# A change to a kernel

A Trainium2 kernel in raw Bass for eight cores. Each change is traced through the code before it is run; then its result is given, and at the end why.

## The inputs

From the reference program:

~~~python
kernel_name = 'mk_conv_seq_d4_conv_nchw512_r2_236206'
~~~

The reference program's inputs, by name, type and shape, before any split over the cores:

~~~text
x: float32 [8, 256, 32, 32]
L0_conv_gn_w: float32 [256]
L0_conv_gn_b: float32 [256]
L0_conv_wq: float32 [256, 256]
L0_conv_bq: float32 [256]
L0_conv_wk: float32 [256, 256]
L0_conv_bk: float32 [256]
L0_conv_wv: float32 [256, 256]
L0_conv_bv: float32 [256]
L0_conv_wp: float32 [256, 256]
L0_conv_bp: float32 [256]
L1_conv_gn_gamma: float32 [256]
L1_conv_gn_beta: float32 [256]
L1_conv_wq: float32 [256, 256]
L1_conv_bq: float32 [256]
L1_conv_wk: float32 [256, 256]
L1_conv_bk: float32 [256]
L1_conv_wv: float32 [256, 256]
L1_conv_bv: float32 [256]
L1_conv_wp: float32 [256, 256]
L1_conv_bp: float32 [256]
L2_conv_Wq: float32 [32, 256]
L2_conv_bq: float32 [32]
L2_conv_Wk: float32 [32, 256]
L2_conv_bk: float32 [32]
L2_conv_Wv: float32 [256, 256]
L2_conv_bv: float32 [256]
L2_conv_gamma: float32 [1]
L3_conv_w_proj: float32 [256, 768]
L3_conv_b_proj: float32 [768]
L3_conv_w_out: float32 [256, 256]
L3_conv_b_out: float32 [256]
~~~

## The kernel

This version passes the check below. Parts that the changes do not touch are left out, as marked.

~~~python
from contextlib import ExitStack
import concourse.bass as bass
from concourse import mybir
F32 = mybir.dt.float32
F32R = mybir.dt.float32r
ALU = mybir.AluOpType
ACT = mybir.ActivationFunctionType
AX_X = mybir.AxisListType.X
CORES = 8
P = 128
C = 256
CT = C // P
N = 1024
NT = N // P
CH = 512
NCH = N // CH
TCH = CH // P
GROUPS = 32
GN_EPS = 1e-6
D = 32
H = 8
HG = P // D
NG = H // HG
ST = 3 * D
SCALE_C = float(C) ** -0.5
SCALE_D = float(D) ** -0.5
DMA = 16
VW = C + 2
BLK = NG * NCH
# ... lines 30 to 32 left out
PAIRS = HG * TCH
SINGLES = NCH * PAIRS
STEP_MAX = SINGLES // NT
LEAD = 4
MAX_FIRST = 4
PV_BANK, DEN_BANK, MAX_BANK = 3, 4, 5
MAX_BANKS = 3
SUM_AT = 4
DIVIDE_AT = 3
DIVIDE_PARTS = 4
ROWS_AT = 4
PROJ_AT = 7
STACKS = [("q", 0, (0,)), ("k", 0, (0,)), ("k", 0, (1,)), ("q", 0, (1,)), ("k", 1, (0, 1)), ("q", 1, (0, 1))]
POOL_STACK = 3
POOL_HEADS = 2
LAG = (2, 2, 3)
SMALL = {}
# ... lines 50 to 56 left out
NS = _at
def build(nc, x, consts, small_dram, w_gn, w2, w3, out):
    ctx = ExitStack()
    with ctx:
        def sb(name, shape, dt=F32):
            return ctx.enter_context(nc.sbuf_tensor(name, shape, dt))
        def sem(name):
            return ctx.enter_context(nc.semaphore(name))
        def sems(name, n):
            return [sem(f"{name}{i}") for i in range(n)]
        banks = ctx.enter_context(nc.psum_tensor("banks", [P, 8, CH], F32))
# ... lines 68 to 72 left out
        PB = 3
# ... lines 74 to 76 left out
        raw = sb("raw", [P, 2, 4, CT, C])
# ... lines 78 to 83 left out
        raw_v2, raw_qk2 = raw2[:, 0:CT * C], raw2[:, CT * C:]
        gamma_wv = raw23[:, RAW3 + RAW2:]
        v_w2 = [sb(f"v_w2_{s}", [P, CT, C], F32R) for s in ("hi", "lo")]
        qk_w2 = [sb(f"qk_w2_{s}", [P, 2, CT, ST], F32R) for s in ("hi", "lo")]
        w_qkv3 = [sb(f"w_qkv3_{s}", [P, 3, CT, C], F32R) for s in ("hi", "lo")]
        out_w = sb("out_w", [P, CT, C])
        small = sb("small", [P, NS])
        ident_mean = sb("ident_mean", [P, 2, P])
        ident, gmean = ident_mean[:, 0, :], ident_mean[:, 1, :]
        ones = sb("ones", [P, D])
        bq_wide = sb("bq_wide", [P, 2, CT, P])
        u_b = sb("u_b", [P, 2, CT])
        o_b = sb("o_b", [P, 3, CT])
        t_b = sb("t_b", [P, 2])
        out_b = sb("out_b", [P, CT])
        def col(l, name):
            at, width = SMALL[l, name]
            return small[:, at:at + width]
        stats = sb("stats", [P, CT, NCH, 6])
        mv = sb("mv", [P, CT, 2])
        gm, dm, vv, ve = (sb(n, [P, CT]) for n in ("gm", "dm", "vv", "ve"))
        neg_half = sb("neg_half", [P, CT])
        neg_one = sb("neg_one", [P, 1])
        neg_scale = sb("neg_scale", [P, 1])
        rstd, gn_s, gn_t = (sb(n, [P, CT]) for n in ("rstd", "gn_s", "gn_t"))
        t_row, row_max, full_max, bias, den, rden = (sb(n, [P, NT]) for n in ("t_row", "row_max", "full_max", "bias", "den", "rden"))
        stacks = [[turned[:, g, 1 - part].rearrange("p (c h) n -> p c h n", c=NCH) for part in range(2)] for g in range(NG)]
        split_at = [a[:, t, :] for a in (u_hi, u_lo) for t in range(CT)]
        split_at += [v.rearrange("p (a j) c -> p a (j c)", a=2)[:, a, :] for v in (v_hi, v_lo) for a in range(2)]
        qk3 = [[(split_at[4 * g + 2 * part], split_at[4 * g + 2 * part + 1]) for part in range(2)] for g in range(NG)]
# ... lines 114 to 124 left out
        consts_loaded, small_loaded, x_loaded = sem("consts_loaded"), sem("small_loaded"), sems("x_loaded", CT)
        wqk_loaded, wvp_loaded, w2_loaded, w3_loaded, out_w_loaded = sems("wqk_loaded", 2), sems("wvp_loaded", 2), sem("w2_loaded"), sem("w3_loaded"), sem("out_w_loaded")
        ones_set, set_for_pool, bq_wide_set = sem("ones_set"), sem("set_for_pool"), sem("bq_wide_set")
        uw_made, vw_made, u_bias_made = (sems(n, 2) for n in ("uw_made", "vw_made", "u_bias_made"))
        uw_hi_done, uw_lo_done, vw_hi_done, vw_lo_done = (sems(n, 2) for n in ("uw_hi_done", "uw_lo_done", "vw_hi_done", "vw_lo_done"))
        u_bias_done, o_bias_made, o_bias_done = (sems(n, 2) for n in ("u_bias_done", "o_bias_made", "o_bias_done"))
        out_b_made, out_b_done = sem("out_b_made"), sem("out_b_done")
        gamma_done, ob2_done = sem("gamma_done"), sem("ob2_done")
        w2_hi, w2_lo, w3_hi, w3_lo = sem("w2_hi"), sem("w2_lo"), sem("w3_hi"), sem("w3_lo")
        chain = sem("chain")
        stats_made = sem("stats_made")
        mv_made, gmean_made, gvar_in, gvar_made, ve_made, rstd_made, norm_made = (
            sems(n, 2) for n in ("mv_made", "gmean_made", "gvar_in", "gvar_made", "ve_made", "rstd_made", "norm_made"))
        h_made = sems("h_made", 2)
        hi_done, lo_done = sems("hi_done", 4), sems("lo_done", 4)
        u_made, u_hi_done, u_lo_done = sems("u_made", 3), sems("u_hi_done", 3), sems("u_lo_done", 3)
        v_made, v_hi_done, v_lo_done, t_made = sems("v_made", 3), sems("v_hi_done", 3), sems("v_lo_done", 3), sems("t_made", 2)
        s_made, bias_set, exp_done, rden_done, p_done = (sems(n, 3) for n in ("s_made", "bias_set", "exp_done", "rden_done", "p_done"))
        turn_made, turned_hi, turned_lo = sems("turn_made", 3), sems("turned_hi", 3), sems("turned_lo", 3)
        acc_made, x_new = sems("acc_made", 3), sems("x_new", 3)
        unit_made, unit_hi, unit_full, unit_lo = sem("unit_made"), sem("unit_hi"), sem("unit_full"), sem("unit_lo")
        stacked, pool_stacked, ones_placed = sems("stacked", len(STACKS)), sem("pool_stacked"), sem("ones_placed")
# ... lines 147 to 151 left out
        inverted, heads_div, proj_made, out_done, stored = (sem(n) for n in ("inverted", "heads_div", "proj_made", "out_done", "stored"))
        def tile(t):
            return slice(t * P, (t + 1) * P)
        def chunk(ch):
            return slice(ch * CH, (ch + 1) * CH)
        def pair(first):
            return banks[:, first:first + 2, :].rearrange("p a n -> p (a n)")
        def value_banks(j2):
            return 4 + 2 * (j2 % 2)
        def turned_half(part, it, half):
            return turned[:, it // TCH, part, half * TCH:(half + 1) * TCH, tile(it % TCH)]
        def turn_bank(half):
            return banks[:, 4 + half, :].rearrange("p (j n) -> p j n", n=P)
        def halves_turned(it, half):
            return NCH * it + half + 1
        VW_BANK = 4
        BIAS_BANK, BIAS = 6, 8
        O_BIAS_BANK = 7
        UNITS = [("q", 0, 0), ("k", 0, 0), ("v", 0, 0), ("v", 0, 1), ("k", 0, 1), ("q", 0, 1),
                 ("q", 1, 0), ("k", 1, 0), ("v", 0, 2), ("v", 0, 3), ("k", 1, 1), ("q", 1, 1)]
        UNIT_BANKS = (0, 1, 6, 7)
        BESIDE = 2
        LATE = 1
        FIRST_BANK = 2
        START3 = [("unit", 2), ("unit", 3), ("unit", 4), ("unit", 5), ("first", 0), ("unit", 6), ("first", 1), ("unit", 7), ("first", 2),
                  ("unit", 8), ("first", 3), ("unit", 9), ("unit", 10)]
        def unit_bank(n):
            return banks[:, UNIT_BANKS[n % len(UNIT_BANKS)], :]
        def qk_before(n):
            return sum(kind != "v" for kind, _, _ in UNITS[:n])
        def unit_whole(k):
            return probs3[PB3 - 1][:, k % HG, :]
        def stack_of(kind, g, ch):
            n = [k == kind and of == g and ch in chunks for k, of, chunks in STACKS].index(True)
            return stacked[n], 3 * DMA * (HG - POOL_HEADS if n == POOL_STACK else HG)
        def unit_index(kind, g, ch):
            return UNITS.index((kind, g, ch))
        RING = []
# ... lines 190 to 193 left out
        def ring(*use):
            n = RING.index(use)
            return n, banks[:, RING_BANK[n], :]
        def ring_before(use):
            return max((n + 1 for n in range(use) if RING_BANK[n] == RING_BANK[use]), default=0)
        def maxima_before(s):
            return min(MAX_FIRST + (STEP_MAX + 2) * s, STEP_MAX * (s + LEAD), (BLK - 1) * SINGLES)
        def maxima_by(s):
            return range(maxima_before(s), maxima_before(s + 1))
        WIDE_FROM = min(s for s in range(STEPS3) if maxima_before(s) == (BLK - 1) * SINGLES) + 1
        four_from = RING.index(("score", WIDE_FROM, 0))
        RING_BANK = [n % RING3 if n < four_from else (MAX_BANK, 0, 1, 2)[(n - four_from) % 4] for n in range(len(RING))]
        def max_bank(c):
            return banks[:, MAX_BANK + c % MAX_BANKS, :]
        def row_bank(n):
            return (ring("rows", n, 0)[1] if n else banks[:, PV_BANK, :])[0:PAIRS, 0:P]
        def proj_bank(t):
            return banks[:, MAX_BANK + 1 + t, :]
        def rows_turned(n):
            return (ring3_full, ring("rows", n, 0)[0] + 1) if n else (rows_made, 1)
        def rows_copied(n):
            return (ring3_free, ring("rows", n, 0)[0] + 1) if n else (rows_done, 1)
        def sum_pairs(s):
            return range((s - SUM_AT) // 2, (s - SUM_AT) // 2 + 1) if s >= SUM_AT and s % 2 == 0 else range(0)
        def stack(eng, n, of_group, done):
            kind, g, chunks = STACKS[n]
            part = "qk".index(kind)
            lo_row, at = (2, 1)[part], slice(chunks[0] * CH, (chunks[-1] + 1) * CH)
            eng.wait_ge(unit_lo, qk_before(unit_index(kind, g, chunks[-1]) + 1))
            for hd in of_group:
                for r in range(3):
                    src = qk3[g][part][r == lo_row][D * hd:D * (hd + 1), at]
                    dst = stacks[g][part][D * r:D * (r + 1), chunks[0]:chunks[-1] + 1, hd, :]
                    src = src.rearrange("p (c n) -> p c n", n=CH)
                    eng.dma_start(dst.bitcast(F32), src.bitcast(F32)).then_inc(done, DMA)
        block = ctx.enter_context(nc.Block())
        @block.sync
        def _(sp):
            sp.dma_start(raw[:, 0, 0:2], w_gn[0][:, 0:2]).then_inc(wqk_loaded[0], DMA)
            sp.dma_start(xa[:, 1, :], x[:, 1, :]).then_inc(x_loaded[1], DMA)
            sp.dma_start(raw[:, 0, 2:4], w_gn[0][:, 2:4]).then_inc(wvp_loaded[0], DMA)
            sp.dma_start(raw[:, 1, 0:2], w_gn[1][:, 0:2]).then_inc(wqk_loaded[1], DMA)
            sp.dma_start(raw[:, 1, 2:4], w_gn[1][:, 2:4]).then_inc(wvp_loaded[1], DMA)
            sp.dma_start(raw2, w2).then_inc(w2_loaded, DMA)
            sp.dma_start(raw3, w3[:, 0:3]).then_inc(w3_loaded, DMA)
            sp.dma_start(out_w[:, :, :], w3[:, 3]).then_inc(out_w_loaded, DMA)
            def place_rows(n):
                sp.wait_ge(*rows_copied(n))
                dst = stacks[n // NCH][0][ST:ST + 1, n % NCH, :, :].rearrange("p h (t q) -> p (h t) q", q=P)
                sp.dma_start(dst.bitcast(F32), max_rows[n % 2].bitcast(F32)).then_inc(rows_placed[n], DMA)
            for n in range(POOL_STACK):
                stack(sp, n, range(HG), stacked[n])
            stack(sp, POOL_STACK, range(POOL_HEADS, HG), stacked[POOL_STACK])
            place_rows(0)
            for n in range(POOL_STACK + 1, len(STACKS)):
                stack(sp, n, range(HG), stacked[n])
            for n in range(1, BLK):
                place_rows(n)
            for ch in range(NCH):
                for t in range(CT):
                    sp.wait_ge(out_done, CT * ch + t + 1)
                    sp.dma_start(out[:, t, chunk(ch)], xa[:, t, chunk(ch)]).then_inc(stored, DMA)
            sp.wait_ge(stored, DMA * NCH * CT)
        @block.tensor
        def _(pe):
            mm = nc.tensor.matmul
            def mm3(dst, lhs, rhs, first, last):
                for n, (i, j) in enumerate(((0, 0), (0, 1), (1, 0))):
                    ins = mm(dst, lhs[i], rhs[j], start=first and n == 0, stop=last and n == 2)
                return ins
            def halves(both, *at):
                return [b[at] for b in both]
            full = slice(0, P)
            h_both, u_both, v_both = (h_hi, h_lo), (u_hi, u_lo), (v_hi, v_lo)
            def make_u_weights(l):
                pe.wait_ge(wqk_loaded[l], DMA)
                if l:
                    pe.wait_ge(exp_done[l - 1], NT)
                for t in range(CT):
                    for m in range(CT):
                        ins = mm(banks[:, 0, t * C:(t + 1) * C], raw[:, l, 0, m, tile(t)], raw[:, l, 1, m, :], start=m == 0, stop=m == CT - 1)
                ins.then_inc(uw_made[l], 1)
            def make_v_weights(l, t):
                if t == 0:
                    pe.wait_ge(wvp_loaded[l], DMA)
                for m in range(CT):
                    mm(banks[:, VW_BANK + t, 0:C], raw[:, l, 2, m, tile(t)], raw[:, l, 3, m, :], start=m == 0, stop=m == CT - 1)
            def make_v_weights_bias(l, t):
                for m in range(CT):
                    ins = mm(banks[:, VW_BANK + t, C:VW], raw[:, l, 0, m, tile(t)], col(l, "bk")[:, m:m + 1].to_broadcast([P, VW - C]), start=m == 0, stop=m == CT - 1)
                ins.then_inc(vw_made[l], 1)
            def make_u_bias(l):
                pe.wait_ge(bq_wide_set, l + 1)
                for t in range(CT):
                    for m in range(CT):
                        mm(banks[:, BIAS_BANK, BIAS + t:BIAS + t + 1], raw[:, l, 1, m, tile(t)], col(l, "bq")[:, m:m + 1], start=m == 0, stop=m == CT - 1)
                for m in range(CT):
                    ins = mm(banks[:, BIAS_BANK, BIAS + CT:BIAS + CT + 1], bq_wide[:, l, m, :], col(l, "bk")[:, m:m + 1], start=m == 0, stop=m == CT - 1)
                ins.then_inc(u_bias_made[l], 1)
            def make_o_bias(l):
                pe.wait_ge(v_lo_done[l], 4)
                for t in range(CT):
                    for m in range(CT):
                        ins = mm(banks[:, O_BIAS_BANK, t:t + 1], raw[:, l, 3, m, tile(t)], col(l, "bv")[:, m:m + 1], start=m == 0, stop=m == CT - 1)
                ins.then_inc(o_bias_made[l], 1)
            def make_out_bias():
                pe.wait_ge(out_w_loaded, DMA)
                pe.wait_ge(v_lo_done[2], 1)
                for t in range(CT):
                    for g in range(NG):
                        ins = mm(banks[:, VW_BANK, t:t + 1], out_w[:, g, tile(t)], col(3, "b")[:, 2 * NG + g:2 * NG + g + 1], start=g == 0, stop=g == NG - 1)
                ins.then_inc(out_b_made, 1)
            def group_mean(l):
                pe.wait_ge(mv_made[l], CT)
                mm(banks[:, 6, 0:CT], gmean, mv[:, :, 0], start=True, stop=True).then_inc(gmean_made[l], 1)
            def group_variance(l):
                pe.wait_ge(gvar_in[l], 1)
                mm(banks[:, 7, 0:CT], gmean, vv[:, :], start=True, stop=True).then_inc(gvar_made[l], 1)
            def convolve_u(l, k):
                which, ch = k % 2, k // 2
                if k == 0:
                    if l < 2:
                        pe.wait_ge(uw_lo_done[l], 1)
                    else:
                        pe.wait_ge(w2_lo, 2)
                        pe.wait_ge(exp_done[l - 1], NT)
                if l < 2:
                    for t in range(CT):
                        pe.wait_ge(hi_done[l], CT * ch + t + 1)
                        for i in range(2):
                            mm(banks[:, k, :], u_w[i][:, t, tile(which)], h_hi[:, t, chunk(ch)], start=t == 0 and i == 0, stop=False)
                    for t in range(CT):
                        pe.wait_ge(lo_done[l], CT * ch + t + 1)
                        ins = mm(banks[:, k, :], u_w[0][:, t, tile(which)], h_lo[:, t, chunk(ch)], start=False, stop=t == CT - 1)
                else:
                    for t in range(CT):
                        pe.wait_ge(lo_done[l], CT * ch + t + 1)
                        ins = mm3(banks[0:ST, k, :], halves(qk_w2, full, which, t), halves(h_both, full, t, chunk(ch)), t == 0, t == CT - 1)
                ins.then_inc(u_made[l], 1)
            def convolve_values(l, j2):
# ... lines 334 to 337 left out
                if j2 == 1 and l:
                    pe.wait_ge(x_new[l - 1], CT * NCH)
                if j2 == 1 and l < 2:
                    pe.wait_ge(u_bias_done[l], 1)
# ... lines 342 to 364 left out
            def turn(l, it):
                pe.wait_ge(p_done[l], it + 1)
                for half in range(NCH):
                    if it == 0:
                        pe.wait_ge(v_lo_done[l], 3)
                    else:
                        pe.wait_ge(turned_lo[l], halves_turned(it - 1, half))
                    for j in range(TCH):
                        ins = nc.tensor.transpose(turn_bank(half)[:, j, :], probs[:, it % PB, tile(half * TCH + j)], ident)
                    ins.then_inc(turn_made[l], 1)
# ... lines 375 to 389 left out
            def attend(l):
                all_keys, early, late = range(NT), range(NT // 2), range(NT // 2, NT)
                if l < 2:
                    for k in range(4):
                        convolve_u(l, k)
                        if l == 0 and k < CT:
                            make_v_weights(0, k)
                            make_v_weights_bias(0, k)
                    convolve_values(l, 0)
                    convolve_values(l, 1)
                else:
                    convolve_u(l, 0)
                    convolve_u(l, 1)
                    convolve_values(l, 0)
                    convolve_values(l, 1)
                    convolve_u(l, 2)
                    convolve_u(l, 3)
                    make_out_bias()
                scores(l, 0)
                scores(l, 1)
                convolve_values(l, 2)
                convolve_values(l, 3)
                for it in range(2, NT):
                    scores(l, it)
                    if l < 2 and it == 2:
                        make_o_bias(l)
                    if it >= LAG[l]:
                        turn(l, it - LAG[l])
                if l < 2:
                    weigh(l, 0, 0, all_keys)
                    turn(l, NT - 2)
                else:
                    weigh(l, 0, 0, early)
                    turn(l, NT - 3)
                    weigh(l, 0, 0, late)
                    turn(l, NT - 2)
                weigh(l, 0, 1, early)
                turn(l, NT - 1)
                weigh(l, 0, 1, late)
                if l < 2:
                    weigh(l, 1, 0, all_keys)
                    weigh(l, 1, 1, all_keys)
            make_u_weights(0)
            pe.wait_ge(consts_loaded, DMA)
            pe.wait_ge(small_loaded, DMA)
            group_mean(0)
            group_variance(0)
            make_u_bias(0)
            attend(0)
            make_u_weights(1)
            group_mean(1)
            make_v_weights(1, 0)
            group_variance(1)
            make_v_weights(1, 1)
            for t in range(CT):
                make_v_weights_bias(1, t)
            make_u_bias(1)
            attend(1)
            attend(2)
            def convolve3(n):
                kind, g, at = UNITS[n]
                dst = unit_bank(n)
                pe.wait_ge(lo_done[3], CT * ((at if kind != "v" else at // 2) + 1))
                if n == 0:
                    pe.wait_ge(w3_lo, 3)
                if BESIDE <= n < 2 * BESIDE:
                    pe.wait_ge(x_new[2], CT + 1 + n - BESIDE)
                if n >= 4:
                    if UNITS[n - 4][0] == "v":
                        pe.wait_ge(unit_hi, n - 3)
                    else:
                        pe.wait_ge(unit_full, qk_before(n - 3))
                if kind == "v":
                    for e in range(2):
                        for t in range(CT):
                            ins = mm3(dst[:, e * C:(e + 1) * C], halves(h_both, full, t, tile(2 * at + e)), halves(w_qkv3, full, 2, t), t == 0, t == CT - 1)
                else:
                    for t in range(CT):
                        ins = mm3(dst, halves(w_qkv3, full, "qk".index(kind), t, tile(g)), halves(h_both, full, t, chunk(at)), t == 0, t == CT - 1)
                ins.then_inc(unit_made, 1)
            def first_maxima(half, t):
                pe.wait_ge(unit_hi, 1 + unit_index("k", 0, half))
                if half or t:
                    pe.wait_ge(first_done, NCH * (half * TCH + t))
                for hd in range(HG):
                    rows = slice(D * hd, D * (hd + 1))
                    ins = mm(banks[:, FIRST_BANK + hd, :], qk3[0][0][0][rows, tile(t)], qk3[0][1][0][rows, chunk(half)], start=True, stop=True)
                    if hd % 2:
                        ins.then_inc(first_made, 1)
# ... lines 479 to 494 left out
            def turn_max3(n):
                pe.wait_ge(head_max_made, n + 1)
                if n:
                    pe.wait_ge(ring3_free, ring_before(ring("rows", n, 0)[0]))
                mm(row_bank(n), head_max[:, n, :], ident, start=True, stop=True).then_inc(rows_turned(n)[0], 1)
# ... lines 500 to 519 left out
            def weigh3(s):
                n, jt = s // NT, s % NT
                pe.wait_ge(ring3_free, ring("score", s, HG - 1)[0] + 1)
                if s == 0:
                    pe.wait_ge(rows_done, 1)
                if jt == 0 and n:
                    pe.wait_ge(pv3_copied, n)
                for hd in range(HG):
                    ins = mm(banks[D * hd:D * (hd + 1), PV_BANK, :], v3[:, jt, (n // NCH * HG + hd) * D:(n // NCH * HG + hd + 1) * D],
                             probs3[s % PB3][:, hd, :], start=jt == 0, stop=jt == NT - 1)
                ins.then_inc(pv3_made, 1)
            def add_denominators(s, first, last):
                for hd in range(HG):
                    ins = mm(banks[D * hd:D * (hd + 1), DEN_BANK, :], ones[:, :], probs3[s % PB3][:, hd, :], start=first, stop=last)
                return ins
            def denominators(k):
                n, at = k // (NT // 2), k % (NT // 2)
                pe.wait_ge(sum3_done, k + 1)
                if at == 0 and n:
                    pe.wait_ge(inverted, (DIVIDE_PARTS - 1) * (n - 1) + 1)
                ins = add_denominators(2 * k, at == 0, at == NT // 2 - 1)
                ins.then_inc(sum3_used, 1)
            def project(ch, t, groups):
                pe.wait_ge(heads_div, groups[-1] * NCH + ch + 1)
                if ch:
                    pe.wait_ge(out_done, t + 1)
                elif t == 0:
                    pe.wait_ge(max3_done, (BLK - 1) * SINGLES)
                for group in groups:
                    ins = mm(proj_bank(t), out_w[:, group, tile(t)], heads[:, group, chunk(ch)], start=group == 0, stop=group == NG - 1)
                if groups[-1] == NG - 1:
                    ins.then_inc(proj_made, 1)
# ... lines 552 to 594 left out
            pe.wait_ge(ring3_free, ring("score", STEPS3 - 1, HG - 1)[0] + 1)
            add_denominators(STEPS3 - 1, False, True).then_inc(den3_made, 1)
            weigh3(STEPS3 - 1)
            for t in range(CT):
                project(1, t, range(1, NG))
        @block.scalar
        def _(act):
            run = nc.scalar.activation
            act.dma_start(xa[:, 0, :], x[:, 0, :]).then_inc(x_loaded[0], DMA)
            act.dma_start(ident_mean[:, :, :], consts).then_inc(consts_loaded, DMA)
            act.dma_start(small[:, :], small_dram).then_inc(small_loaded, DMA)
            def split_u_weights(l):
                act.wait_ge(uw_made[l], 1)
                run(u_w[0].rearrange("p t c -> p (t c)"), banks[:, 0, :], ACT.Copy).then_inc(uw_hi_done[l], 1)
            def split_v_weights(l):
                act.wait_ge(vw_made[l], CT)
                run(v_w[0][:, :, :], banks[:, VW_BANK:VW_BANK + CT, 0:VW], ACT.Copy).then_inc(vw_hi_done[l], 1)
            def normalise(l, ch):
                act.wait_ge(norm_made[l], 1)
                for t in range(CT):
                    run(h_hi[:, t, chunk(ch)], xa[:, t, chunk(ch)], ACT.Identity, bias=gn_t[:, t:t + 1], scale=gn_s[:, t:t + 1]).then_inc(hi_done[l], 1)
            def split_input(l, ch, tiles=range(CT)):
                for t in tiles:
                    act.wait_ge(x_new[l - 1], CT * ch + t + 1)
                    run(h_hi[:, t, chunk(ch)], xa[:, t, chunk(ch)], ACT.Copy).then_inc(hi_done[l], 1)
            def split_u(l, k):
                which, ch = k % 2, k // 2
                act.wait_ge(u_made[l], k + 1)
                if l < 2:
                    if k == 0:
                        act.wait_ge(u_bias_done[l], 1)
                    run(u_hi[:, which, chunk(ch)], banks[:, k, :], ACT.Identity, bias=u_b[:, l, which:which + 1]).then_inc(u_hi_done[l], 1)
                else:
                    run((q2, k2)[which][:, chunk(ch)], banks[0:ST, k, :], ACT.Identity, bias=col(2, ("bq", "bk")[which])[0:ST, :]).then_inc(u_hi_done[l], 1)
            def split_values(l, j2):
                act.wait_ge(v_made[l], j2 + 1)
                first = value_banks(j2)
                run(v_hi[:, 2 * j2:2 * j2 + 2, :], banks[:, first:first + 2, 0:C], ACT.Copy).then_inc(v_hi_done[l], 1)
            def exps(l, it):
                act.wait_ge(bias_set[l], it + 1)
                if it >= PB:
                    act.wait_ge(turn_made[l], halves_turned(it - PB, NCH - 1))
                run(probs[:, it % PB, :], pair(2 * (it % 2)), ACT.Exp, bias=bias[:, it:it + 1], scale=SCALE_C if l < 2 else 1.0,
                    accum_out=den[:, it:it + 1]).then_inc(exp_done[l], 1)
            def split_turned(l, it):
                for half in range(NCH):
                    act.wait_ge(turn_made[l], halves_turned(it, half))
                    run(turned_half(0, it, half), turn_bank(half), ACT.Copy).then_inc(turned_hi[l], 1)
            def attend(l):
                if l < 2:
                    if l:
                        split_v_weights(l)
                    for k in range(4):
                        split_u(l, k)
                        if l == 0 and k == 1:
                            split_v_weights(l)
                    split_values(l, 0)
                    split_values(l, 1)
                else:
                    split_u(l, 0)
                    split_u(l, 1)
                    split_values(l, 0)
                    split_values(l, 1)
                    split_u(l, 2)
                    split_u(l, 3)
                exps(l, 0)
                split_values(l, 2)
                exps(l, 1)
                split_values(l, 3)
                for it in range(2, NT):
                    if it > 2:
                        if it >= LAG[l]:
                            split_turned(l, it - LAG[l])
                        exps(l, it)
                    else:
                        exps(l, it)
                        if it >= LAG[l]:
                            split_turned(l, it - LAG[l])
                for it in range(NT - LAG[l], NT):
                    split_turned(l, it)
            split_u_weights(0)
            normalise(0, 0)
            normalise(0, 1)
            attend(0)
            act.wait_ge(w2_loaded, DMA)
            run(qk_w2[0].rearrange("p a t c -> p (a t c)"), raw_qk2, ACT.Copy).then_inc(w2_hi, 1)
            act.wait_ge(gamma_done, 1)
            run(v_w2[0].rearrange("p t c -> p (t c)"), gamma_wv, ACT.Copy).then_inc(w2_hi, 1)
            split_u_weights(1)
            normalise(1, 0)
            normalise(1, 1)
            attend(1)
            split_input(2, 0)
            act.wait_ge(w3_loaded, DMA)
            for part in range(3):
                run(w_qkv3[0][:, part], raw3[:, part], ACT.Copy).then_inc(w3_hi, 1)
            split_input(2, 1)
            attend(2)
            split_input(3, 0)
            def unit_high(n):
                kind, g, at = UNITS[n]
                act.wait_ge(unit_made, n + 1)
                if kind == "v":
                    run(v3[:, 2 * at:2 * at + 2, :].rearrange("p t c -> p (t c)"), unit_bank(n), ACT.Copy).then_inc(unit_hi, 1)
                else:
                    part = "qk".index(kind)
                    run(qk3[g][part][0][:, chunk(at)], unit_bank(n), ACT.Identity, bias=col(3, "b")[:, part * NG + g:part * NG + g + 1]).then_inc(unit_hi, 1)
            def unit_entire(n):
                kind, g, at = UNITS[n]
                if kind == "v":
                    return
                part, k = "qk".index(kind), qk_before(n)
                if k >= HG:
                    act.wait_ge(unit_lo, k - HG + 1)
                run(unit_whole(k), unit_bank(n), ACT.Identity, bias=col(3, "b")[:, part * NG + g:part * NG + g + 1]).then_inc(unit_full, 1)
            def copy_rows(n):
                act.wait_ge(*rows_turned(n))
                if n >= 2:
                    act.wait_ge(rows_placed[n - 2], DMA)
                run(max_rows[n % 2], row_bank(n), ACT.Copy, scale=-1.0).then_inc(rows_copied(n)[0], 1)
            def exp3(s):
                if s == PB3 - 1:
# ... lines 717 to 724 left out
                for hd in range(HG):
                    use, src = ring("score", s, hd)
                    act.wait_ge(ring3_full, use + 1)
                    run(probs3[s % PB3][:, hd, :], src, ACT.Exp, scale=SCALE_D).then_inc(ring3_free, 1)
            def copy_heads(n):
                act.wait_ge(pv3_made, (n + 1) * NT)
                if n:
                    act.wait_ge(heads_div, n)
                run(heads_raw, banks[:, PV_BANK, :], ACT.Copy).then_inc(pv3_copied, 1)
            for n in range(BESIDE):
                unit_high(n)
# ... lines 736 to 746 left out
                n, jt = s // NT, s % NT
                exp3(s)
                if jt == 0 and n:
                    copy_heads(n - 1)
                if jt == ROWS_AT and n + 1 < BLK:
                    copy_rows(n + 1)
        @block.gpsimd
        def _(pool):
            tt = nc.gpsimd.tensor_tensor
            pool.wait_ge(set_for_pool, 1)
            pool.wait_ge(small_loaded, DMA)
            for l in range(2):
                tt(bq_wide[:, l, :, :], ones[:, 0:1].unsqueeze(2).to_broadcast([P, CT, P]), col(l, "bq").unsqueeze(2).to_broadcast([P, CT, P]),
                   ALU.mult).then_inc(bq_wide_set, 1)
            def attend(l):
                for it in range(NT):
                    pool.wait_ge(exp_done[l], it + 1)
                    tt(rden[:, it:it + 1], den[:, it:it + 1], neg_one[:, :], ALU.pow).then_inc(rden_done[l], 1)
                    pool.wait_ge(rden_done[l], it + 1)
                    tt(probs[:, it % PB, :], probs[:, it % PB, :], rden[:, it:it + 1].to_broadcast([P, N]), ALU.mult).then_inc(p_done[l], 1)
            for l in range(3):
                if l < 2:
                    pool.wait_ge(ve_made[l], 1)
                    tt(rstd[:, :], ve[:, :], neg_half[:, :], ALU.pow).then_inc(rstd_made[l], 1)
                if l == 0:
                    pool.wait_ge(w2_loaded, DMA)
                    tt(gamma_wv, raw_v2, col(2, "gamma").to_broadcast([P, CT * C]), ALU.mult).then_inc(gamma_done, 1)
                attend(l)
            def place_ones(g):
                pool.wait_ge(acc_made[2], CT * (g + 1))
                nc.gpsimd.memset(stacks[g][1][ST:ST + 1, :, :].bitcast(F32), 1.0).then_inc(ones_placed, 1)
                pool.wait_ge(ones_placed, g + 1)
            def unit_low(n):
                kind, g, at = UNITS[n]
                if kind == "v":
                    return
                hi, lo = qk3[g]["qk".index(kind)]
                pool.wait_ge(unit_full, qk_before(n) + 1)
                tt(lo[:, chunk(at)], unit_whole(qk_before(n)), hi[:, chunk(at)].bitcast(F32), ALU.subtract).then_inc(unit_lo, 1)
            place_ones(0)
            for n in range(BESIDE):
                unit_low(n)
            pool.wait_ge(hi_done[3], CT + 1)
            tt(h_lo[:, 0, chunk(1)], xa[:, 0, chunk(1)], h_hi[:, 0, chunk(1)].bitcast(F32), ALU.subtract).then_inc(lo_done[3], 1)
            for n in range(BESIDE, len(UNITS)):
                unit_low(n)
                if UNITS[n] == ("q", 0, 1):
                    stack(pool, POOL_STACK, range(POOL_HEADS), pool_stacked)
            pool.wait_ge(unit_lo, qk_before(len(UNITS)))
            for g in range(1, NG):
                place_ones(g)
            def sum_pair(k):
                pool.wait_ge(ring3_free, ring("score", 2 * k + 1, HG - 1)[0] + 1)
                pool.wait_ge(pv3_made, 2 * k + 1)
                both, other = (probs3[s % PB3].rearrange("p h n -> p (h n)") for s in (2 * k, 2 * k + 1))
                tt(both, both, other, ALU.add).then_inc(sum3_done, 1)
            def divide_heads(n):
                pool.wait_ge(inverted, (DIVIDE_PARTS - 1) * (n + 1))
                pool.wait_ge(pv3_copied, n + 1)
                tt(heads[:, n // NCH, chunk(n % NCH)], heads_raw, rden3[:, :], ALU.mult).then_inc(heads_div, 1)
            for k in range(STEPS3 // 2 - 1):
                sum_pair(k)
                if k % (NT // 2) == 1 and k > 1:
                    divide_heads(k // (NT // 2) - 1)
        @block.vector
        def _(dve):
            tt, ts, stt = nc.vector.tensor_tensor, nc.vector.tensor_scalar, nc.vector.scalar_tensor_tensor
            links = [0]
            def link(ins):
                links[0] += 1
                ins.then_inc(chain, 1)
                dve.wait_ge(chain, links[0])
            nc.vector.memset(neg_half[:, :], -0.5)
            nc.vector.memset(neg_one[:, :], -1.0)
            nc.vector.memset(ones[:, :], 1.0).then_inc(set_for_pool, 1)
            link(nc.vector.memset(neg_scale[:, :], -SCALE_C))
            def statistics(ch, tiles=range(CT)):
                for t in tiles:
                    nc.vector.bn_stats(stats[:, t, ch, :], xa[:, t, chunk(ch)]).then_inc(stats_made, 1)
            def normalise(l):
                dve.wait_ge(stats_made, (l + 1) * CT * NCH)
                for t in range(CT):
                    nc.vector.bn_aggr(mv[:, t, :], stats[:, t, :, :].rearrange("p a s -> p (a s)")).then_inc(mv_made[l], 1)
                dve.wait_ge(gmean_made[l], 1)
                tt(dm[:, :], mv[:, :, 0], banks[:, 6, 0:CT], ALU.subtract).then_inc(chain, 1)
                nc.vector.tensor_copy(gm[:, :], banks[:, 6, 0:CT])
                links[0] += 1
                dve.wait_ge(chain, links[0])
                link(tt(dm[:, :], dm[:, :], dm[:, :], ALU.mult))
                tt(vv[:, :], dm[:, :], mv[:, :, 1], ALU.add).then_inc(gvar_in[l], 1)
                dve.wait_ge(gvar_made[l], 1)
                ts(ve[:, :], banks[:, 7, 0:CT], GN_EPS, None, ALU.add).then_inc(ve_made[l], 1)
                if l:
                    split_u_weights(l)
                dve.wait_ge(rstd_made[l], 1)
                link(tt(gn_s[:, :], rstd[:, :], col(l, "gn_w"), ALU.mult))
                for t in range(CT):
                    ins = stt(out=gn_t[:, t:t + 1], in0=gm[:, t:t + 1], scalar=gn_s[:, t:t + 1], in1=col(l, "gn_b")[:, t:t + 1],
                              op0=ALU.mult, op1=ALU.subtract, reverse1=True)
                ins.then_inc(norm_made[l], 1)
                dve.wait_ge(norm_made[l], 1)
            def split_normalised(l, ch):
                for t in range(CT):
                    ts(h[:, t, chunk(ch)], xa[:, t, chunk(ch)], gn_s[:, t:t + 1], gn_t[:, t:t + 1], ALU.mult, ALU.add).then_inc(h_made[l], 1)
                if l == 0 and ch == 0:
                    split_u_weights(0)
                for t in range(CT):
                    part = ch * CT + t + 1
                    dve.wait_ge(h_made[l], part)
                    dve.wait_ge(hi_done[l], part)
                    tt(h_lo[:, t, chunk(ch)], h[:, t, chunk(ch)], h_hi[:, t, chunk(ch)].bitcast(F32), ALU.subtract).then_inc(lo_done[l], 1)
            def split_input(l, ch, tiles=range(CT)):
                for t in tiles:
                    dve.wait_ge(hi_done[l], ch * CT + t + 1)
                    tt(h_lo[:, t, chunk(ch)], xa[:, t, chunk(ch)], h_hi[:, t, chunk(ch)].bitcast(F32), ALU.subtract).then_inc(lo_done[l], 1)
            def split_u_weights(l):
                dve.wait_ge(uw_hi_done[l], 1)
                tt(u_w[1].rearrange("p t c -> p (t c)"), banks[:, 0, :], u_w[0].rearrange("p t c -> p (t c)").bitcast(F32), ALU.subtract).then_inc(uw_lo_done[l], 1)
            def split_v_weights(l):
                dve.wait_ge(vw_hi_done[l], 1)
                tt(v_w[1][:, :, :], banks[:, VW_BANK:VW_BANK + CT, 0:VW], v_w[0][:, :, :].bitcast(F32), ALU.subtract).then_inc(vw_lo_done[l], 1)
            def keep_u_bias(l):
                dve.wait_ge(u_bias_made[l], 1)
                nc.vector.tensor_copy(u_b[:, l, :], banks[:, BIAS_BANK, BIAS:BIAS + CT])
                nc.vector.tensor_copy(t_b[:, l:l + 1], banks[:, BIAS_BANK, BIAS + CT:BIAS + CT + 1]).then_inc(u_bias_done[l], 1)
            def keep_o_bias(l):
                dve.wait_ge(o_bias_made[l], 1)
                tt(o_b[:, l, :], banks[:, O_BIAS_BANK, 0:CT], col(l, "bp"), ALU.add).then_inc(o_bias_done[l], 1)
            def keep_out_bias():
                dve.wait_ge(out_b_made, 1)
                tt(out_b[:, :], banks[:, VW_BANK, 0:CT], col(3, "b_out"), ALU.add).then_inc(out_b_done, 1)
# ... lines 878 to 888 left out
            def split_values(l, j2):
                first = value_banks(j2)
                dve.wait_ge(v_hi_done[l], j2 + 1)
                if l < 2:
                    ts(t_row[:, 2 * j2:2 * j2 + 2].unsqueeze(2), banks[:, first:first + 2, C:C + 1], t_b[:, l:l + 1], None, ALU.add).then_inc(t_made[l], 1)
                tt(v_lo[:, 2 * j2:2 * j2 + 2, :], banks[:, first:first + 2, 0:C], v_hi[:, 2 * j2:2 * j2 + 2, :].bitcast(F32), ALU.subtract).then_inc(v_lo_done[l], 1)
            def row_maximum(l, it):
                at = slice(it, it + 1)
                dve.wait_ge(s_made[l], it + 1)
                link(nc.vector.tensor_reduce(row_max[:, at], pair(2 * (it % 2)), AX_X, ALU.max))
                if l < 2:
                    dve.wait_ge(t_made[l], it // 2 + 1)
                    link(tt(full_max[:, at], row_max[:, at], t_row[:, at], ALU.add))
                    stt(out=bias[:, at], in0=full_max[:, at], scalar=t_row[:, at], in1=neg_scale[:, :], op0=ALU.subtract, op1=ALU.mult).then_inc(bias_set[l], 1)
                else:
                    ts(bias[:, at], row_max[:, at], -1.0, None, ALU.mult).then_inc(bias_set[l], 1)
            def split_turned(l, it):
                for half in range(NCH):
                    dve.wait_ge(turned_hi[l], halves_turned(it, half))
                    tt(turned_half(1, it, half), turn_bank(half), turned_half(0, it, half).bitcast(F32), ALU.subtract).then_inc(turned_lo[l], 1)
            def finish(l, ch, mt):
                dve.wait_ge(acc_made[l], ch * CT + mt + 1)
                stt(out=xa[:, mt, chunk(ch)], in0=banks[:, 6 + mt, :], scalar=o_b[:, l, mt:mt + 1], in1=xa[:, mt, chunk(ch)],
                    op0=ALU.add, op1=ALU.add).then_inc(x_new[l], 1)
            def attend(l):
                if l < 2:
                    if l:
                        split_v_weights(l)
                    for k in range(4):
                        split_u(l, k)
                        if l == 0 and k == 1:
                            split_v_weights(l)
                    split_values(l, 0)
                    split_values(l, 1)
                else:
                    split_u(l, 0)
                    split_u(l, 1)
                    split_values(l, 0)
                    split_values(l, 1)
                    split_u(l, 2)
                    split_u(l, 3)
                    keep_out_bias()
                row_maximum(l, 0)
                row_maximum(l, 1)
                split_values(l, 2)
                if l < 2:
                    split_values(l, 3)
                for it in range(2, NT):
                    row_maximum(l, it)
                    if l < 2 and it == 2:
                        keep_o_bias(l)
                    if l == 2 and it == 2:
                        split_values(l, 3)
                    if it >= LAG[l]:
                        split_turned(l, it - LAG[l])
                if l == 2:
                    split_turned(l, NT - 3)
                finish(l, 0, 0)
                split_turned(l, NT - 2)
                split_turned(l, NT - 1)
                finish(l, 0, 1)
# ... lines 950 to 985 left out
            def row_max3(c):
                n, m = 1 + c // SINGLES, c % SINGLES
                dve.wait_ge(max3_made, c + 1)
                nc.vector.tensor_reduce(half_max[:, n % 2, m // NCH, m % NCH:m % NCH + 1], max_bank(c), AX_X, ALU.max).then_inc(max3_done, 1)
                if m == SINGLES - 1:
                    dve.wait_ge(max3_done, c + 1)
                    join_halves(n)
            def join_halves(n):
                nc.vector.tensor_reduce(head_max[:, n, :], half_max[:, n % 2, :, :], AX_X, ALU.max).then_inc(head_max_made, 1)
            def first_maxima(half, t):
                of_heads = half_max[:, 0, :, half].rearrange("p (h t) -> p h t", h=HG)
                for at in range(0, HG, 2):
                    dve.wait_ge(first_made, NCH * (half * TCH + t) + at // 2 + 1)
                    nc.vector.tensor_reduce(of_heads[:, at:at + 2, t], banks[:, FIRST_BANK + at:FIRST_BANK + at + 2, :], AX_X, ALU.max).then_inc(first_done, 1)
# ... lines 1000 to 1014 left out
            def divide_last():
                n = BLK - 1
                dve.wait_ge(inverted, (DIVIDE_PARTS - 1) * BLK)
                dve.wait_ge(pv3_made, STEPS3)
                tt(heads[:, n // NCH, chunk(n % NCH)], banks[:, PV_BANK, :], rden3[:, :], ALU.mult).then_inc(heads_div, 1)
            def add_projection(ch, t):
                dve.wait_ge(proj_made, ch * CT + t + 1)
                stt(out=xa[:, t, chunk(ch)], in0=proj_bank(t), scalar=out_b[:, t:t + 1], in1=xa[:, t, chunk(ch)],
                    op0=ALU.add, op1=ALU.add).then_inc(out_done, 1)
# ... lines 1024 to 1053 left out
def kernel(**inputs):
# ... lines 1055 to 1059 left out
    def tiles(w):
        return w.reshape(-1, P, w.shape[-1]).transpose(1, 0, 2)
    def columns(v):
        return v.reshape(-1, P).T
# ... lines 1064 to 1069 left out
    for l, (gn_w, gn_b) in enumerate((("gn_w", "gn_b"), ("gn_gamma", "gn_beta"))):
# ... lines 1071 to 1074 left out
    small += [np.tile(inputs[f"L2_conv_{name}"], P // D).reshape(P, 1) for name in ("bq", "bk")]
# ... lines 1076 to 1079 left out
    stacked = [tiles(np.tile(inputs[f"L2_conv_{name}"].T, (1, 3))).reshape(P, CT * ST) for name in ("Wq", "Wk")]
# ... lines 1081 to 1084 left out
    aps = {name: nc.dram_tensor(f"in_{name}", a.shape, F32, kind="ExternalInput").ap() for name, a in arrays.items()}
    x = nc.dram_tensor("in_x", (P, CT, N), F32, kind="ExternalInput").ap()
    out = nc.dram_tensor("out", (P, CT, N), F32, kind="ExternalOutput").ap()
# ... lines 1088 to 1093 left out
~~~

## The check

Each version is built for the chip and then run in the instruction-level simulator with its race detector on. The run must end, and the outputs must be finite and agree with the reference within bounds. A version can fail by a data race, a semaphore race, a deadlock, NaN or inf, wrong values, a read of memory that it has not written, or a refusal by the build. The simulator fills memory that was never written with NaN and refuses most reads of bytes that still belong to an earlier tile.

## Change 1, to the kernel above

~~~diff
--- before.py
+++ after.py
@@ -90,6 +90,7 @@
         small = sb("small", [P, NS])
         ident_mean = sb("ident_mean", [P, 2, P])
         ident, gmean = ident_mean[:, 0, :], ident_mean[:, 1, :]
+        dev_mean = sb("dev_mean", [P, P])
         ones = sb("ones", [P, D])
         bq_wide = sb("bq_wide", [P, 2, CT, P])
         u_b = sb("u_b", [P, 2, CT])
@@ -101,7 +102,7 @@
             return small[:, at:at + width]
         stats = sb("stats", [P, CT, NCH, 6])
         mv = sb("mv", [P, CT, 2])
-        gm, dm, vv, ve = (sb(n, [P, CT]) for n in ("gm", "dm", "vv", "ve"))
+        gm, vv, ve = (sb(n, [P, CT]) for n in ("gm", "vv", "ve"))
         neg_half = sb("neg_half", [P, CT])
         neg_one = sb("neg_one", [P, 1])
         neg_scale = sb("neg_scale", [P, 1])
@@ -133,8 +134,9 @@
         w2_hi, w2_lo, w3_hi, w3_lo = sem("w2_hi"), sem("w2_lo"), sem("w3_hi"), sem("w3_lo")
         chain = sem("chain")
         stats_made = sem("stats_made")
-        mv_made, gmean_made, gvar_in, gvar_made, ve_made, rstd_made, norm_made = (
-            sems(n, 2) for n in ("mv_made", "gmean_made", "gvar_in", "gvar_made", "ve_made", "rstd_made", "norm_made"))
+        dev_mean_set = sem("dev_mean_set")
+        mv_made, dmean_made, gmean_made, gvar_in, gvar_made, ve_made, rstd_made, norm_made = (
+            sems(n, 2) for n in ("mv_made", "dmean_made", "gmean_made", "gvar_in", "gvar_made", "ve_made", "rstd_made", "norm_made"))
         h_made = sems("h_made", 2)
         hi_done, lo_done = sems("hi_done", 4), sems("lo_done", 4)
         u_made, u_hi_done, u_lo_done = sems("u_made", 3), sems("u_hi_done", 3), sems("u_lo_done", 3)
@@ -166,6 +168,7 @@
             return NCH * it + half + 1
         VW_BANK = 4
         BIAS_BANK, BIAS = 6, 8
+        DMEAN_BANK, GMEAN_BANK, GVAR_BANK = 1, 2, 7
         O_BIAS_BANK = 7
         UNITS = [("q", 0, 0), ("k", 0, 0), ("v", 0, 0), ("v", 0, 1), ("k", 0, 1), ("q", 0, 1),
                  ("q", 1, 0), ("k", 1, 0), ("v", 0, 2), ("v", 0, 3), ("k", 1, 1), ("q", 1, 1)]
@@ -277,16 +280,20 @@
                 if t == 0:
                     pe.wait_ge(wvp_loaded[l], DMA)
                 for m in range(CT):
-                    mm(banks[:, VW_BANK + t, 0:C], raw[:, l, 2, m, tile(t)], raw[:, l, 3, m, :], start=m == 0, stop=m == CT - 1)
+                    ins = mm(banks[:, VW_BANK + t, 0:C], raw[:, l, 2, m, tile(t)], raw[:, l, 3, m, :], start=m == 0, stop=m == CT - 1)
+                ins.then_inc(vw_made[l], 1)
             def make_v_weights_bias(l, t):
                 for m in range(CT):
                     ins = mm(banks[:, VW_BANK + t, C:VW], raw[:, l, 0, m, tile(t)], col(l, "bk")[:, m:m + 1].to_broadcast([P, VW - C]), start=m == 0, stop=m == CT - 1)
                 ins.then_inc(vw_made[l], 1)
-            def make_u_bias(l):
-                pe.wait_ge(bq_wide_set, l + 1)
-                for t in range(CT):
+            def make_u_bias(l, tiles):
+                if l:
+                    pe.wait_ge(x_new[l - 1], CT + 1)
+                for t in tiles:
                     for m in range(CT):
                         mm(banks[:, BIAS_BANK, BIAS + t:BIAS + t + 1], raw[:, l, 1, m, tile(t)], col(l, "bq")[:, m:m + 1], start=m == 0, stop=m == CT - 1)
+            def make_t_bias(l):
+                pe.wait_ge(bq_wide_set, l + 1)
                 for m in range(CT):
                     ins = mm(banks[:, BIAS_BANK, BIAS + CT:BIAS + CT + 1], bq_wide[:, l, m, :], col(l, "bk")[:, m:m + 1], start=m == 0, stop=m == CT - 1)
                 ins.then_inc(u_bias_made[l], 1)
@@ -305,10 +312,13 @@
                 ins.then_inc(out_b_made, 1)
             def group_mean(l):
                 pe.wait_ge(mv_made[l], CT)
-                mm(banks[:, 6, 0:CT], gmean, mv[:, :, 0], start=True, stop=True).then_inc(gmean_made[l], 1)
+                pe.wait_ge(dev_mean_set, 1)
+                mm(banks[:, DMEAN_BANK, 0:CT], dev_mean[:, :], mv[:, :, 0], start=True, stop=True).then_inc(dmean_made[l], 1)
+                mm(banks[:, GMEAN_BANK, 0:CT], gmean, mv[:, :, 0], start=True, stop=True).then_inc(gmean_made[l], 1)
+                mm(banks[:, GVAR_BANK, 0:CT], gmean, mv[:, :, 1], start=True, stop=False)
             def group_variance(l):
                 pe.wait_ge(gvar_in[l], 1)
-                mm(banks[:, 7, 0:CT], gmean, vv[:, :], start=True, stop=True).then_inc(gvar_made[l], 1)
+                mm(banks[:, GVAR_BANK, 0:CT], gmean, vv[:, :], start=False, stop=True).then_inc(gvar_made[l], 1)
             def convolve_u(l, k):
                 which, ch = k % 2, k // 2
                 if k == 0:
@@ -434,16 +444,19 @@
             pe.wait_ge(small_loaded, DMA)
             group_mean(0)
             group_variance(0)
-            make_u_bias(0)
+            make_u_bias(0, range(CT))
+            make_t_bias(0)
             attend(0)
             make_u_weights(1)
+            make_u_bias(1, [0])
             group_mean(1)
-            make_v_weights(1, 0)
-            group_variance(1)
-            make_v_weights(1, 1)
             for t in range(CT):
                 make_v_weights_bias(1, t)
-            make_u_bias(1)
+            group_variance(1)
+            for t in range(CT):
+                make_v_weights(1, t)
+            make_u_bias(1, [1])
+            make_t_bias(1)
             attend(1)
             attend(2)
             def convolve3(n):
@@ -607,11 +620,14 @@
                 act.wait_ge(uw_made[l], 1)
                 run(u_w[0].rearrange("p t c -> p (t c)"), banks[:, 0, :], ACT.Copy).then_inc(uw_hi_done[l], 1)
             def split_v_weights(l):
-                act.wait_ge(vw_made[l], CT)
+                act.wait_ge(vw_made[l], 2 * CT)
                 run(v_w[0][:, :, :], banks[:, VW_BANK:VW_BANK + CT, 0:VW], ACT.Copy).then_inc(vw_hi_done[l], 1)
+            def square_deviations(l):
+                act.wait_ge(dmean_made[l], 1)
+                run(vv[:, :], banks[:, DMEAN_BANK, 0:CT], ACT.Square).then_inc(gvar_in[l], 1)
             def normalise(l, ch):
-                act.wait_ge(norm_made[l], 1)
                 for t in range(CT):
+                    act.wait_ge(norm_made[l], t + 1)
                     run(h_hi[:, t, chunk(ch)], xa[:, t, chunk(ch)], ACT.Identity, bias=gn_t[:, t:t + 1], scale=gn_s[:, t:t + 1]).then_inc(hi_done[l], 1)
             def split_input(l, ch, tiles=range(CT)):
                 for t in tiles:
@@ -673,6 +689,7 @@
                 for it in range(NT - LAG[l], NT):
                     split_turned(l, it)
             split_u_weights(0)
+            square_deviations(0)
             normalise(0, 0)
             normalise(0, 1)
             attend(0)
@@ -681,6 +698,7 @@
             act.wait_ge(gamma_done, 1)
             run(v_w2[0].rearrange("p t c -> p (t c)"), gamma_wv, ACT.Copy).then_inc(w2_hi, 1)
             split_u_weights(1)
+            square_deviations(1)
             normalise(1, 0)
             normalise(1, 1)
             attend(1)
@@ -753,6 +771,8 @@
         @block.gpsimd
         def _(pool):
             tt = nc.gpsimd.tensor_tensor
+            pool.wait_ge(consts_loaded, DMA)
+            tt(dev_mean[:, :], ident, gmean, ALU.subtract).then_inc(dev_mean_set, 1)
             pool.wait_ge(set_for_pool, 1)
             pool.wait_ge(small_loaded, DMA)
             for l in range(2):
@@ -828,23 +848,17 @@
                 for t in range(CT):
                     nc.vector.bn_aggr(mv[:, t, :], stats[:, t, :, :].rearrange("p a s -> p (a s)")).then_inc(mv_made[l], 1)
                 dve.wait_ge(gmean_made[l], 1)
-                tt(dm[:, :], mv[:, :, 0], banks[:, 6, 0:CT], ALU.subtract).then_inc(chain, 1)
-                nc.vector.tensor_copy(gm[:, :], banks[:, 6, 0:CT])
-                links[0] += 1
-                dve.wait_ge(chain, links[0])
-                link(tt(dm[:, :], dm[:, :], dm[:, :], ALU.mult))
-                tt(vv[:, :], dm[:, :], mv[:, :, 1], ALU.add).then_inc(gvar_in[l], 1)
+                nc.vector.tensor_copy(gm[:, :], banks[:, GMEAN_BANK, 0:CT])
                 dve.wait_ge(gvar_made[l], 1)
-                ts(ve[:, :], banks[:, 7, 0:CT], GN_EPS, None, ALU.add).then_inc(ve_made[l], 1)
+                ts(ve[:, :], banks[:, GVAR_BANK, 0:CT], GN_EPS, None, ALU.add).then_inc(ve_made[l], 1)
                 if l:
                     split_u_weights(l)
                 dve.wait_ge(rstd_made[l], 1)
                 link(tt(gn_s[:, :], rstd[:, :], col(l, "gn_w"), ALU.mult))
                 for t in range(CT):
-                    ins = stt(out=gn_t[:, t:t + 1], in0=gm[:, t:t + 1], scalar=gn_s[:, t:t + 1], in1=col(l, "gn_b")[:, t:t + 1],
-                              op0=ALU.mult, op1=ALU.subtract, reverse1=True)
-                ins.then_inc(norm_made[l], 1)
-                dve.wait_ge(norm_made[l], 1)
+                    stt(out=gn_t[:, t:t + 1], in0=gm[:, t:t + 1], scalar=gn_s[:, t:t + 1], in1=col(l, "gn_b")[:, t:t + 1],
+                        op0=ALU.mult, op1=ALU.subtract, reverse1=True).then_inc(norm_made[l], 1)
+                dve.wait_ge(norm_made[l], CT)
             def split_normalised(l, ch):
                 for t in range(CT):
                     ts(h[:, t, chunk(ch)], xa[:, t, chunk(ch)], gn_s[:, t:t + 1], gn_t[:, t:t + 1], ALU.mult, ALU.add).then_inc(h_made[l], 1)
~~~

### Trace

**Step 1. The hunks.**
- `dev_mean` [P, P] F32 is a new SBUF tensor and `dm` is dropped.
- New semaphores are `dev_mean_set` and `dmean_made[2]`.
- New bank names are DMEAN 1, GMEAN 2 and GVAR 7. The group mean was in bank 6.
- `make_v_weights` now increments `vw_made`. `make_u_bias` is split into per-tile work and `make_t_bias`, with an `x_new[l - 1]` wait for l=1.
- `group_mean` issues three matmuls, the third opening a group in bank 7. `group_variance` closes it with `start=False`.
- The PE order for layer 1 changes: u bias 0 comes before the group mean, v bias columns precede v weights, and u bias 1 comes after both.
- ACT waits `vw_made` at 2*CT, gains `square_deviations`, and waits `norm_made` at t+1.
- Pool makes `dev_mean` first.
- DVE loses the `dm`/`vv` work and one wait on `chain`. `norm_made` is incremented per tile.

**Step 2. Space and semaphores.** SBUF grows by about 500 bytes per partition; the total cannot be formed, because allocations are left out. The three new semaphores join roughly 150 visible or implied ones.

**Step 3. Who writes `dev_mean` before its read?** Pool runs `pool.wait_ge(consts_loaded, DMA)` and then `tt(dev_mean, ident, gmean, subtract)`, with three SBUF operands, legal for Pool. ACT issues that DMA in its first lines, before any wait. PE waits `dev_mean_set` at 1 before reading. `dev_mean` is never rewritten, so layer 1 meets the same value.

**Step 4. Is the arithmetic the same?** Old: `vv = (mean - gm)^2 + var`, then gmean applied. New: bank 1 = (I - gmean)ᵀ·mean, which is mean - gm for a symmetric averaging matrix, and the square hides the sign. Bank 7 = gmean·var + gmean·dev². The values agree up to rounding in fp32. How `consts` is built is left out, but the old use of gmean needs it to be the group average.

**Step 5. Does the split group in bank 7 accumulate?** The third matmul has `start=True, stop=False` and clears bits in bank 7. The later one has `start=False`. What touches bank 7 in between? For l=0 nothing is issued. For l=1, `make_v_weights_bias(1, 0)` and `(1, 1)` write banks 4 and 5. The Trainium skill's PSUM page says a first matmul clears only its own bank, so the bits in bank 7 stay set and the second adds.

**Step 6. Prior readers of banks 1, 2 and 7 in layer 1.** Banks 0-3 were last read by `exps(0, it)`, and `make_u_weights(1)` waits `exp_done[0]` at NT = 8. The DVE row maxima precede each exp through `bias_set`. Bank 7 was last read by `finish(0, 1, 1)`; DVE then does `bn_aggr`, and PE waits `mv_made[1]` at 2, later on DVE's in-order queue. Those orders hold.

**Step 7. Next writers of those banks.** Bank 1: `convolve_u(l, 1)` follows `group_variance`, which waited `gvar_in`, the increment of the ACT square reading bank 1. Bank 2: `convolve_u(l, 2)` waits `hi_done[l]` at 3. That ACT increment follows `norm_made`, which follows the gm copy on DVE. Bank 7 is read by `ve` after `gvar_made`; the next writer is `convolve_values(l, 1)`, which waits `u_bias_done[l]`, a DVE increment after `ve`. While DVE reads bank 2, ACT reads bank 1 and PE writes 7, 4, 5 or 6, so no bank is shared.

**Step 8. Bank 6 written early in layer 1.** `make_u_bias(1, [0])` runs before `group_mean(1)`, so `mv_made` no longer guards it. Can it hit a `finish` read? It waits `x_new[0]` at CT+1 = 3. `finish` reads bank 6+mt. The printed order starts (0,0), (0,1), and the chunk-1 calls are left out. `acc_made` is waited at ch*CT+mt+1, and `convolve3` waits the same counter at 3 before bank 6 and at 4 before bank 7. Three therefore means (1,0) has read bank 6. `finish(0, 1, 1)` may still run, on bank 7. The wait closes the access and causes no cycle, as PE has already issued every `weigh` of layer 0.

**Step 9. Do the values in bank 6 survive?** Column 8 is written early. The group mean now goes to bank 2, and then column 9 and column 10 are written with `start=True`. Bits are cleared but data is kept, and each group is finished before the next opens. `keep_u_bias` reads after `u_bias_made`, on the last matmul. For l=0 the order is columns 8, 9, 10, and `bq_wide_set` is still waited before `bq_wide` is read.

**Step 10. Banks 4 and 5 in reversed order.** Layer 1 writes columns 256:258 first, then 0:256 with `start=True`. The bias columns keep their bytes, just as layer 0's weight columns do. The previous readers are the `split_turned` calls on ACT and DVE; DVE's follows ACT's by `turned_hi` and precedes `mv_made[1]`, and PE has waited for that. Of `raw`, the bias reads only `raw[:, 1, 0]`, covered by the `wqk_loaded` wait; the weights still wait `wvp_loaded` at t=0.

**Step 11. `vw_made` count.** Layer 0: weights 0, bias 0, weights 1, bias 1 give 1, 2, 3, 4. Layer 1: bias, bias, weights, weights give 4. ACT waits 4 in both. All increments come from PE in order, so the wait means all four groups are done. For layer 0 ACT reaches it after `split_u(0, 1)`, and PE issues those groups by then without needing ACT's answer.

**Step 12. `square_deviations`.** ACT may read PSUM and write SBUF. Square has immediate operands, and the `Exp` in `exp3` likewise passes no bias. The `vv` write in layer 1 follows `dmean_made[1]`, later on PE than the old `vv` read. Layer 0's PE read waits for the ACT increment of `gvar_in`.

**Step 13. Waits removed from DVE.** The gm copy carries no increment, and both `chain` waits after it are gone. Could `stt` read stale gm? `ve` follows on DVE with `ve_made`; Pool waits that and increments `rstd_made`, and DVE waits for it. In-order completion on DVE puts the copy before `ve`. `link(gn_s)` adds another wait. `link` counts still match their increments, since the manual pair was removed together.

**Step 14. `mv` reuse.** `mv[:, :, 1]` is read by PE before `gvar_made[0]`, which DVE waits before the next `bn_aggr`. No hazard remains.

**Step 15. `norm_made`.** ACT waits 1 for tile 0 and 2 for tile 1, matching `gn_t` columns written in that order; `gn_s` was completed by its link. For chunk 1 both are already met. DVE waits 2 before using `gn_t` as a scalar.

**Step 16. Cycle search.** Layer 0: DVE `mv_made`, Pool `dev_mean_set`, PE means, ACT square, PE variance, DVE ve, Pool rstd, DVE norm. ACT's earlier `split_u_weights(0)` needs only `uw_made`. Layer 1: ACT first needs `gamma_done`, which Pool gave before `attend(0)`, and then `uw_made[1]`. DVE's `split_u_weights(1)` needs `uw_hi_done[1]`, issued before the square. No cycle appears.

**Step 17. Weighing.** No fault was found. The riskiest new access is the early write of bank 6 in layer 1, closed by `pe.wait_ge(x_new[l - 1], CT + 1)`. Next is the group left open in bank 7, which no other start reaches. The remaining doubt is in the left-out lines and the unformed SBUF total. The forecast is that this version passes.

Verdict before the run: it passes the check (chance of passing: 90 in 100).

### Result

The version passed the check. It also gave the right result on a Trainium2 chip.

## Why change 1 passed

A near version failed with a data race:

~~~text
PsumBankConflict: PSUM bank conflict (core 0): Activation READ(banks) and the earlier PE WRITE(banks) both use PSUM bank 4, partitions 0-31, and nothing orders them: the earlier instruction is PE instruction #370 and engine Activation is only synchronized with PE instructions through #368.
Prior Instruction I-596 :  PE Matmult out=[dt.float32@banks_set+2048:[[4096, 128], [1, 256]]] in=[dt.float32@raw_set+3840:[[4096, 128], [1, 256]], dt.float32@raw_set+3328:[[4096, 128], [1, 128]]] start_tensor_calc=False stop_tensor_calc=True tile_size=(128, 128) tile_position=(0, 0) 
[cut]
~~~

From that version to this one:

~~~diff
--- before.py
+++ after.py
@@ -281,5 +281,6 @@
                     pe.wait_ge(wvp_loaded[l], DMA)
                 for m in range(CT):
-                    mm(banks[:, VW_BANK + t, 0:C], raw[:, l, 2, m, tile(t)], raw[:, l, 3, m, :], start=m == 0, stop=m == CT - 1)
+                    ins = mm(banks[:, VW_BANK + t, 0:C], raw[:, l, 2, m, tile(t)], raw[:, l, 3, m, :], start=m == 0, stop=m == CT - 1)
+                ins.then_inc(vw_made[l], 1)
             def make_v_weights_bias(l, t):
                 for m in range(CT):
@@ -620,5 +621,5 @@
                 run(u_w[0].rearrange("p t c -> p (t c)"), banks[:, 0, :], ACT.Copy).then_inc(uw_hi_done[l], 1)
             def split_v_weights(l):
-                act.wait_ge(vw_made[l], CT)
+                act.wait_ge(vw_made[l], 2 * CT)
                 run(v_w[0][:, :, :], banks[:, VW_BANK:VW_BANK + CT, 0:VW], ACT.Copy).then_inc(vw_hi_done[l], 1)
             def square_deviations(l):
~~~

The easiest place to break is `split_v_weights` on ACT. For layer 1, PE now issues both `make_v_weights_bias` groups, then `group_variance(1)`, and only then the weights for banks 4 and 5. The rule comes from the code and the message: a wait orders ACT only after PE work up to the matmul that brings the semaphore to the awaited count.

In the near version only the bias groups incremented `vw_made[1]`. ACT's `act.wait_ge(vw_made[l], CT)` was met at 2, before any weight matmul. The message names I-596, out at element 2048, which is bank 4, 256 columns. Its operands start at 3840 and 3328 in `raw`, so it is layer 1, t=0, m=1 of `make_v_weights`, the last matmul of that group. ACT was synchronized only through #368, and the matmul is #370. The reader's own line is cut off, but ACT's next read of bank 4 in its program after the layer 1 square and `normalise` calls is the `v_w[0]` copy in `split_v_weights(1)`, whose wait the repair changes.

In this version `ins.then_inc(vw_made[l], 1)` follows each weight group and ACT waits for `2 * CT`, which is 4. That takes two bias and two weight groups in either order, so layer 0 is covered too.

The kernel before the change was safe with `CT`, because both counted bias groups of layer 1 came after both weight groups, and TensorE matmuls complete in program order according to the Trainium skill's TensorE page.

The trace in hindsight. The forecast was right. Step 11 decided it: it counted 1 to 4 in both layers and tied the fourth increment to all four groups. Two details are false. Step 1 says DVE loses "one wait on `chain`"; two go, the manual `dve.wait_ge(chain, links[0])` and the one inside the removed `link(tt(dm...))`, as step 13 has it. Step 8 says `convolve3` "waits the same counter"; it waits `x_new[2]`, while the new line waits `x_new[0]`. Step 8 also leaned on the left-out chunk-1 `finish` calls, and step 7 on the partly left-out `convolve_values`. The result settles the doubts about the SBUF total, the early bank 6 write and the open group in bank 7.

To carry over. When matmul groups that fill one PSUM bank are reordered and a reader counts their semaphore, check that the awaited count can be reached only after every group it reads, in each layer's issue order.
